# A change to a kernel

A Trainium2 kernel in raw Bass. Each change is traced through the code before it is run; then its result is given, and at the end why.

## The inputs

The reference program's inputs, by name, type and shape:

~~~text
L0_attn_x: float32 [2, 2048, 256]
L0_attn_Wq: float32 [256, 256]
L0_attn_Wk: float32 [256, 256]
L0_attn_Wv: float32 [256, 512]
L0_attn_Wg: float32 [256, 512]
L0_attn_Wgk1: float32 [256, 16]
L0_attn_Wgk2: float32 [16, 256]
L0_attn_bgk2: float32 [256]
L0_attn_Wo: float32 [512, 256]
L0_attn_g_norm_weight: float32 [128]
L0_ffn_Wr: float32 [256, 8]
L0_ffn_W1: float32 [8, 256, 384]
L0_ffn_W2: float32 [8, 384, 256]
L0_ffn_W3: float32 [8, 256, 384]
L1_attn_ln_gamma: float32 [256]
L1_attn_ln_beta: float32 [256]
L1_attn_W_in: float32 [256, 1024]
L1_attn_conv_w: float32 [512, 1, 4]
L1_attn_conv_b: float32 [512]
L1_attn_A_log: float32 [16]
L1_attn_B_mat: float32 [16, 512]
L1_attn_C_mat: float32 [512, 16]
L1_attn_D_vec: float32 [512]
L1_attn_Wd: float32 [512, 512]
L1_attn_bd: float32 [512]
L1_attn_W_out: float32 [512, 256]
L1_ffn_Wq: float32 [2048, 256]
L1_ffn_keys: float32 [8, 128, 2, 128]
L1_ffn_W_in: float32 [512, 256]
L1_ffn_W_out: float32 [256, 512]
L1_ffn_in_a: float32 [4096, 256]
L1_ffn_in_b: float32 [4096, 512]
L1_ffn_out_a: float32 [4096, 512]
L1_ffn_out_b: float32 [4096, 256]
L2_attn_W_ret: float32 [256, 256]
L2_attn_b_ret: float32 [256]
L2_attn_ln1_scale: float32 [256]
L2_attn_ln1_bias: float32 [256]
L2_attn_W1: float32 [256, 1024]
L2_attn_b1: float32 [1024]
L2_attn_W2: float32 [1024, 256]
L2_attn_b2: float32 [256]
L2_attn_ln2_scale: float32 [256]
L2_attn_ln2_bias: float32 [256]
L2_ffn_k0: bool [512, 1024]
L2_ffn_k1: bool [1024, 1024]
L2_ffn_k2: bool [1024, 256]
L2_ffn_s0: float32 []
L2_ffn_s1: float32 []
L2_ffn_s2: float32 []
L3_attn_q_proj_weight: float32 [256, 256]
L3_attn_k_proj_weight: float32 [256, 256]
L3_attn_v_proj_weight: float32 [256, 256]
L3_attn_o_proj_weight: float32 [256, 256]
L3_ffn_theta: float32 [256, 256]
L3_ffn_phi: float32 [256, 256]
L3_ffn_theta_noise: float32 [256, 256]
L3_ffn_phi_noise: float32 [256, 256]
~~~

## The kernel

This version passes the check below. Parts that the changes do not touch are left out, as marked.

~~~python
from contextlib import ExitStack
import concourse.bass as bass
from concourse import mybir
ALU = mybir.AluOpType
ACT = mybir.ActivationFunctionType
F32 = mybir.dt.float32
F32R = mybir.dt.float32r
BF16 = mybir.dt.bfloat16
U32 = mybir.dt.uint32
I32 = mybir.dt.int32
U8 = mybir.dt.uint8
AX = mybir.AxisListType
T = 4096
NB = 8
BW = 512
# ... lines 16 to 19 left out
class Step:
    def __init__(self, sem, by=1):
        self.sem, self.by, self.n, self.at, self.known = sem, by, 0, {}, False
    def tick(self, *key):
        self.n += self.by
        self.at[key] = self.n
        return self.sem, self.by
    def has(self, *key):
        if not self.known or any(isinstance(k, int) and k < 0 for k in key):
            return self.sem, self.at.get(key, 0) if self.known else 0
        return self.sem, self.at[key]
    def now(self):
        return self.sem, self.n
    def total(self):
        return self.sem, max(self.at.values(), default=0)
# ... lines 35 to 41 left out
        self.tiles, self.slot, self.before, self.empty = tiles, {}, {}, {}
# ... lines 43 to 57 left out
    def tile(self, *key):
        return self.tiles[self.slot.get(key, 0)]
    def emptied(self, step, *key):
        if (step, key) not in self.empty.setdefault(key, []):
            self.empty[key].append((step, key))
        return step.tick(*key)
class Mute:
    def then_inc(self, *_):
        return self
# ... lines 67 to 75 left out
    def wait_ge(self, sem, value):
        if self.eng is not None and value > self.seen.get(id(sem), 0):
            self.seen[id(sem)] = value
            self.eng.wait_ge(sem, value)
# ... lines 80 to 124 left out
def build(nc, d, out):
    ctx = ExitStack()
    with ctx:
# ... lines 128 to 145 left out
        PS = [PAIR[i // 2][:, i % 2, :] for i in range(8)]
# ... lines 147 to 178 left out
            dve.tensor_copy(onesr[:, :], onesm[:, 0:1]).then_inc(*K.dve.tick("ones"))
# ... lines 180 to 243 left out
        def in_turn(gens, beside=None):
            beside = beside or iter(())
# ... lines 246 to 258 left out
        def norm_all(S, ps, sqs, ready, xn):
# ... lines 260 to 262 left out
            def dve_all(dve, beside=None):
                in_turn([dve_norm(dve, S, ps, (n,), both(xT, n), both(xn, n), [], rstd[n % 4]) for n in range(NB)],
                        beside)
# ... lines 266 to 274 left out
        def layer0():
# ... lines 276 to 288 left out
            QK = sb("QK", [128, 4, BW])
# ... lines 290 to 352 left out
            LN, AT, FF = stage("ln0"), stage("gla"), stage("moe")
            psa, psf = banks(PS[0:4]), banks(PS[4:8])
            pe_all, dve_all, act_all = norm_all(LN, psf, [t_[:, i:i + 2, :] for t_ in (QK, ob) for i in (0, 2)],
# ... lines 356 to 383 left out
            def pe_attn(pe):
# ... lines 385 to 459 left out
                pe.wait_ge(*W0.total())
# ... lines 461 to 510 left out
            def pe_route(pe):
                pe.wait_ge(*W0.total())
# ... lines 513 to 597 left out
            def dve_attn(dve):
# ... lines 599 to 607 left out
                def decays(n, j):
                    dve.wait_ge(*AT.dve.has("gk", n, j))
                    dve.wait_ge(*AT.act.has("ln", n, j))
                    dve.tensor_tensor(exb[j][:, :], exb[j][:, :], exa[j][:, :], ALU.subtract).then_inc(*AT.dve.tick("sub", n, j))
# ... lines 612 to 616 left out
                    dve.tensor_tensor(dv[j], cv[j], cv[j][:, :, 63:64].broadcast_to([128, 4, 128]), ALU.subtract).then_inc(
# ... lines 618 to 642 left out
                    dve.tensor_copy(kt[c % 2][:, :], psa.tile("kt", n, c)[:, 0:256]).then_inc(*psa.emptied(AT.dve, "kt", n, c))
# ... lines 644 to 727 left out
            def dve_route(dve):
# ... lines 729 to 743 left out
                dve.tensor_tensor(w8[:, 0, :], m8[:, :, 1], m8[:, :, 0], ALU.subtract).then_inc(*FF.dve.tick("w0"))
# ... lines 745 to 759 left out
            def dve_places(dve):
# ... lines 761 to 782 left out
                dve.tensor_tensor(pflat, iflat, counts, ALU.subtract).then_inc(*FF.dve.tick("pos0"))
# ... lines 784 to 803 left out
                hi, lo, flat = phi[:, :, 0], plo[:, :, 0], posf[:, :, :].rearrange("p s c -> p (s c)")
                dve.tensor_scalar(hi, flat, 1 / 128, 63.5 / 128, ALU.mult, ALU.subtract).then_inc(*FF.dve.tick("hi0"))
                own()
                dve.tensor_scalar(hi, hi, 12582912.0, None, ALU.add).then_inc(*FF.dve.tick("hi1"))
                own()
                dve.tensor_scalar(hi, hi, 12582912.0, None, ALU.subtract).then_inc(*FF.dve.tick("phi"))
                own()
                dve.scalar_tensor_tensor(out=lo, in0=hi, scalar=-128.0, in1=flat, op0=ALU.mult, op1=ALU.add).then_inc(
                    *FF.dve.tick("plo"))
            def dve_moe(dve):
                dve_places(dve)
                yield
                for b in range(2 * NC // HOT):
# ... lines 817 to 819 left out
                    dve.tensor_tensor(hi1[b % 2], iot[:, None, 0:TILES].broadcast_to([128, HOT, TILES]),
                                      phi[:, ms, :].broadcast_to([128, HOT, TILES]), ALU.is_equal).then_inc(*FF.dve.tick("hi", b))
# ... lines 822 to 877 left out
            def act_attn(act):
                def decays(n, j):
                    act.wait_ge(*AT.dve.has("q", n - 1, j))
                    act.wait_ge(*W0.total())
# ... lines 882 to 900 left out
                def values(n, c):
                    act.wait_ge(*AT.pe.has("o", *back(n, c, 2)))
                    act.wait_ge(*AT.pe.has("v", n, c))
                    act.activation(vt[c % 2][:, :], psa.tile("v", n, c)[:, :], ACT.Copy).then_inc(*psa.emptied(AT.act, "v", n, c))
                def outputs(n, c):
                    act.wait_ge(*AT.pe.has("wo", n - 1, 1))
                    act.wait_ge(*AT.pe.has("o", n, c))
                    act.activation(ob[:, :, c * 128:(c + 1) * 128], psa.tile("o", n, c)[:, :].rearrange("p (h t) -> p h t", h=4),
                                   ACT.Copy).then_inc(*psa.emptied(AT.act, "o", n, c))
# ... lines 910 to 980 left out
            def act_moe(act):
                yield from delay(2 * NC // HOT + 1 + BEFORE)
                def columns(i):
                    act.wait_ge(*FF.pe.has("g", i - 2))
                    act.wait_ge(*FF.pe.has("xT", i))
                    act.activation(xsT[i % 2][:, :, :].rearrange("p a b -> p (a b)"), psf.tile("xT", i)[:, 0:256],
                                   ACT.Copy).then_inc(*psf.emptied(FF.act, "xT", i))
# ... lines 988 to 1007 left out
            def pool_moe(pool):
# ... lines 1009 to 1018 left out
                for b in range(2 * NC // HOT):
                    c = b * HOT % NC
                    pool.wait_ge(*FF.dve.has("hi", b))
# ... lines 1022 to 1024 left out
                pool.wait_ge(*ROWS.total())
# ... lines 1026 to 1038 left out
                for y in YSO:
                    pool.wait_ge(*y.total())
# ... lines 1041 to 1078 left out
        def layer1():
# ... lines 1080 to 1125 left out
            LN, SW, MA, PR = stage("ln1"), stage("keys"), stage("mamba"), stage("peer")
# ... lines 1127 to 1147 left out
            def pe_keys(pe):
                for _ in range(10):
                    yield
                pe.wait_ge(*W1K.total())
# ... lines 1152 to 1160 left out
            def act_keys(act):
                for _ in range(10):
                    yield
                for kk in range(2):
                    for g in range(4):
                        act.wait_ge(*SW.pe.has("ws", kk, g))
                        act.activation(WS[:, kk, g * 512:(g + 1) * 512], psk.tile("ws", kk, g)[:, :], ACT.Copy).then_inc(
# ... lines 1168 to 1183 left out
            def pe_mamba(pe):
                pe.wait_ge(*W1M.total())
# ... lines 1186 to 1265 left out
            def pe_peer(pe):
                for t in range(2):
                    yield from pe_route(pe, t)
                def first_half(t):
# ... lines 1270 to 1276 left out
                    pe.wait_ge(*W1P.total())
                    pe.wait_all(psk.freed("hid", t))
                    chain(pe, p[:, :], [(xn[:, k, ts], Pi[:, k, :]) for k in range(2)]).then_inc(*PR.pe.tick("hid", t))
                def finish(t):
                    p = psk.fill("peer", t)
                    pe.wait_ge(*PR.act.has("hgT", t))
                    pe.wait_all(psk.freed("peer", t))
                    for m in range(2):
                        ms = slice(m * 128, (m + 1) * 128)
                        chain(pe, p[:, ms], [(Po[:, k, ms], hgT[:, k * 128:(k + 1) * 128]) for k in range(4)], stop=False)
                        for h in range(8):
                            pe.wait_ge(*PR.act.has("dg", t, h))
                            pe.matmul(p[:, ms], GB[:, h, 512 + m * 128:640 + m * 128], dg[h], start=False, stop=h == 7,
                                      skip_group_check=True).then_inc(*PR.pe.tick("oacc", t, m, h))
# ... lines 1291 to 1319 left out
            def dve_mamba(dve):
# ... lines 1321 to 1341 left out
                dve.wait_ge(*W1M.total())
# ... lines 1343 to 1500 left out
            def dve(dve):
                in_turn([dve_norm(dve, LN, psm, (n,), both(xT, n), both(xn, n), [], root[n]) for n in range(NB)], no_keys())
                dve.wait_ge(*LN.dve.has(NB - 1, "rstd"))
                dve.wait_ge(*LN.act.has(NB - 1, "var"))
# ... lines 1505 to 1511 left out
            def act_mamba(act):
                for n in range(NB):
# ... lines 1514 to 1527 left out
                    for i in range(5):
                        yield from at.to(AT["ae"][i])
                        if i == 0:
# ... lines 1531 to 1533 left out
                            act.activation(Bx[:, :], psm.tile("B", n)[:, :], ACT.Copy).then_inc(*psm.emptied(MA.act, "B", n))
# ... lines 1535 to 1569 left out
            def act_peer(act):
                for _ in range(8):
                    yield
                def first_half(t):
                    act.wait_ge(*PR.dve.has("lin", t - 1, 7))
                    act.wait_ge(*PR.pe.has("xt", t))
                    act.activation(xt_[:, :], psk.tile("xt", t)[:, 0:256], ACT.Copy).then_inc(*psk.emptied(PR.act, "xt", t))
                def diagonals(t):
                    act.wait_ge(*PR.pe.has("hgT", t))
                    for h in range(8):
                        act.wait_ge(*PR.dve.has("lin2", t, h if h < 4 else 7))
                        act.wait_ge(*PR.pe.has("oacc", t - 1, 1, h))
                        act.activation(dg[h], ident[:, :], ACT.Copy, scale=lin[:, 8 + h:9 + h]).then_inc(*PR.act.tick("dg", t, h))
                first_half(0)
                for t in range(NT):
# ... lines 1585 to 1597 left out
                    act.activation(hgT[:, :], psk.tile("hgT", t)[:, :], ACT.Copy).then_inc(*psk.emptied(PR.act, "hgT", t))
# ... lines 1599 to 1604 left out
            def act(act):
# ... lines 1606 to 1608 left out
                act.wait_ge(*W1M.total())
                act.activation(sA[:, :], Al[:, :], ACT.Exp).then_inc(*MA.act.tick("A0"))
                act.wait_ge(*MA.act.has("A0"))
                act.activation(sA[:, :], sA[:, :], ACT.Copy, scale=-0.5).then_inc(*MA.act.tick("A"))
# ... lines 1613 to 1618 left out
            def pool(pool):
                pool.wait_ge(*LN.pe.total())
                pool.wait_ge(*SW.pe.total())
# ... lines 1622 to 1632 left out
        def layer2():
# ... lines 1634 to 1668 left out
            LN, SG, RT, BN = stage("ln2"), stage("signs"), stage("reten"), stage("binary")
# ... lines 1670 to 1686 left out
            def pe_mean(pe, S, key):
                p = psr.fill(*key, "mu")
                pe.wait_ge(*K.dve.has("ones"))
# ... lines 1690 to 1701 left out
            def dve_mean(dve, S, key, src, xa_, free):
                dve.wait_all(free)
                dve.wait_ge(*S.pe.has(*key, "mu"))
                dve.tensor_tensor(xa_, src, psr.tile(*key, "mu")[:, None, :].broadcast_to([128, 2, BW]), ALU.subtract).then_inc(
# ... lines 1706 to 1736 left out
            def dve_signs0(dve):
                dve.wait_ge(*WK0.total())
                for k in range(2):
                    dve.tensor_tensor(K0[:, k, :], raw0[:, k, :], raw0[:, 2 + k, :], ALU.subtract).then_inc(*SG.dve.tick("K0", k))
            def dve_signs1(dve, ks):
                dve.wait_ge(*WK1.total())
                for k in ks:
                    dve.tensor_scalar(K1[:, k, :], raw[:, k, :], 2.0, -1.0, ALU.mult, ALU.add).then_inc(*SG.dve.tick("K1", k))
            def dve_signs2(dve):
                dve.wait_ge(*WK2.total())
# ... lines 1747 to 1752 left out
            def pe_reten(pe):
                def sig(n):
                    for m in range(2):
                        ms = slice(m * 128, (m + 1) * 128)
                        p = psr.fill("sig", n, m)
                        pe.wait_ge(*W2R.total())
# ... lines 1759 to 1854 left out
            def dve_reten(dve):
# ... lines 1856 to 1873 left out
                dve.tensor_tensor(W1l[:, :, :].rearrange("p a b -> p (a b)"), W1_,
                                  W1h[:, :, :].rearrange("p a b -> p (a b)").bitcast(F32), ALU.subtract).then_inc(*RT.dve.tick("W1"))
                for n in range(NB):
# ... lines 1877 to 1882 left out
                    if n == 0:
                        dve.wait_ge(*RT.act.has("W2"))
                        dve.tensor_tensor(W2l[:, :, :].rearrange("p a b -> p (a b)"), W2_,
                                          W2h[:, :, :].rearrange("p a b -> p (a b)").bitcast(F32), ALU.subtract).then_inc(*RT.dve.tick("W2"))
# ... lines 1887 to 1895 left out
                    def low(k):
                        dve.wait_ge(*RT.dve.has("n1", n, "out", k))
                        dve.wait_ge(*RT.act.has("n1", n, "high", k))
                        dve.tensor_tensor(sql[:, k, :], h_[:, k, :], sqh[:, k, :].bitcast(F32), ALU.subtract).then_inc(
# ... lines 1900 to 1906 left out
                    for m in range(8):
                        yield from at.to(AT["fl"] + m // 2)
                        dve.wait_ge(*RT.act.has("f", n, m))
                        dve.tensor_tensor(fr[m % 2][:, 1, :], bh[:, m % 2, :], fr[m % 2][:, 0, :].bitcast(F32), ALU.subtract).then_inc(
# ... lines 1911 to 1988 left out
            def act_reten(act):
# ... lines 1990 to 1996 left out
                act.wait_ge(*W2R.total())
                sig(0)
                act.wait_ge(*W2U.total())
                act.activation(W1h[:, :, :].rearrange("p a b -> p (a b)"), W1_, ACT.Copy).then_inc(*RT.act.tick("W1"))
                act.wait_ge(*W2D.total())
                act.activation(W2h[:, :, :].rearrange("p a b -> p (a b)"), W2_, ACT.Copy).then_inc(*RT.act.tick("W2"))
# ... lines 2003 to 2035 left out
            def act_binary(act):
                act.wait_ge(*BN.dve.has("s2"))
                act.wait_ge(*LN.dve.has(1, "bc"))
# ... lines 2039 to 2066 left out
            def pool(pool):
                def split_x(n):
                    pool.wait_ge(*BN.dve.has("xa", n))
                    pool.tensor_tensor(xa[:, 1, :, :], xr2(n), xa[:, 0, :, :].bitcast(F32), ALU.subtract).then_inc(
                        *BN.pool.tick("xa", n))
                split_x(0)
                for n in range(NB):
                    for m in range(8):
                        pool.wait_ge(*RT.dve.has("W1"))
                        pool.wait_ge(*BN.act.has("f1", n, m))
                        pool.tensor_tensor(f1[:, 1, m, :], fa[:, m % 3, :], f1[:, 0, m, :].bitcast(F32), ALU.subtract).then_inc(
# ... lines 2078 to 2080 left out
                    for m in range(8):
                        pool.wait_ge(*BN.dve.has("f2", n, m))
                        pool.tensor_tensor(f2[m % 2][:, 1, :], fa[:, (m + 2) % 3, :], f2[m % 2][:, 0, :].bitcast(F32),
                                           ALU.subtract).then_inc(*BN.pool.tick("f2", n, m))
                layer_end(pool, *names)
            return {"pe": pe, "dve": dve, "act": act, "pool": pool, "sp": sp}
        def layer3():
# ... lines 2088 to 2103 left out
            Va = sb("Va", [128, 16, 288])
            osb, On, inv = (sb(n_, [128, BW]) for n_ in ("osb", "On", "inv"))
# ... lines 2106 to 2108 left out
            hi, lo = ([sb(f"{n_}{i}", [128, BW], F32R) for i in range(3)] for n_ in ("hi", "lo"))
# ... lines 2110 to 2114 left out
            NQ, NJ = 4, 8
            TURN = 16
# ... lines 2117 to 2119 left out
            LN, WT, PH, PP, MN = stage("ln3"), stage("weights"), stage("phase"), stage("prep"), stage("attn")
            psx, po = banks(PS[0:7]), banks([PS[7]])
            pe_all, dve_all, act_all = norm_all(LN, psx, [b_[:, :, :] for b_ in bi], lambda n: [], xn)
            phase_done = ("phase", NB - 1, 1)
            def sp(sp):
                sp.dma_start(WQK[:, :, :, :], d["aWqk"]).then_inc(*W3A.tick("aWqk"))
                sp.dma_start(Wvn[:, :, :], d["aWv"]).then_inc(*W3A.tick("aWv"))
                sp.wait_ge(*WT.dve.has("WoP0"))
                for j in range(4):
                    sp.dma_start(WoP[32 * j:32 * j + 16, :, :], d["aWo"][:, j, :, :]).then_inc(*W3O.tick(j))
                for i, n_ in enumerate(("theta", "theta_noise", "phi", "phi_noise")):
                    sp.dma_start(th4[i][:, :, :], d[n_]).then_inc(*W3T.tick(n_))
                def result(n):
                    sp.wait_ge(*XT.has("attn", 4 * (n // 4) + 3, n % 4, 1))
                    sp.dma_start(both(out, n), both(xT, n)).then_inc(*OUT.tick(n))
                def place(j, n):
# ... lines 2136 to 2142 stand in the diff
                                r = 64 * col + 32 * pr + 16 * hh
                                for from_, o_ in places:
                                    o_ += 64 * hh
                                    sp.dma_start(to[j % 2][o_:o_ + 16, pr, bs].bitcast(F32), from_[at(j, n)][r:r + 16, :].bitcast(F32)).then_inc(
                                        *PL[at(j, n)].tick(j, n, col, pr, o_))
                def shift(j, n):
                    sp.wait_ge(*PP.dve.has("max", j, n))
                    for pr in range(2):
                        for hh in range(2):
                            row = QS[j % 2][64 * hh + 48:64 * hh + 49, pr, n * BW:(n + 1) * BW].bitcast(F32)
# ... lines 2153 to 2155 left out
                for u in range(NJ * NQ + 2):
                    if u < NJ * NQ:
# ... lines 2158 to 2164 left out
                sp.wait_ge(*OUT.total())
            def nothing(chunks):
                for _ in range(chunks):
                    yield
            PHASE, PROJECT, SEEK, VALUES, ATTEND = (0.0, 0.055), (0.2, 0.3), 1.0, (4.2, 0.12), 6.0
            def at_pace(chunks, step):
                for _ in chunks:
                    yield step
            def everything(qk, phase, prep, v, main, last):
                def seek():
                    for u in range(NJ * NQ):
                        yield from at_pace(prep(*divmod(u, 4)), (u % 4 + 1) / (8 * (u % 4) + 10))
                    yield from at_pace(last(), 0.1)
                def attend():
                    for u in range(NJ * NQ):
                        yield from at_pace(main(*divmod(u, 4)), (u % 4 + 1) / (12 * (u % 4) + 13))
                def project():
                    for n in range(2):
                        qk(0, n)
                        yield
                return on_clock((PHASE[0], at_pace(phase(), PHASE[1])), (PROJECT[0], at_pace(project(), PROJECT[1])), (SEEK, seek()),
                                (VALUES[0], at_pace(v(), VALUES[1])), (ATTEND, attend()))
            def beside(n, step):
                return {1: "qk", 2: "max"}.get(step)
            def at(j, n):
                return (4 * j + n) % 3
# ... lines 2191 to 2194 left out
            def placed_before(j, n):
                return placed(*divmod(4 * j + n - 3, 4))
            def preceding(j, n):
                return (j, n - 1) if n else (j - 1, NQ - 1)
            def ahead(j, n):
                return divmod(4 * j + n + 2, 4)
            class Tail:
                def __init__(self):
                    self.gen = iter(())
                def step(self):
                    next(self.gen, None)
                def drain(self):
                    for _ in self.gen:
                        pass
            def pe_phase(pe):
                for n in range(NB):
                    for m in range(2):
                        ms = slice(m * 128, (m + 1) * 128)
                        for i in range(2):
                            p = psx.fill("phase", n, m, i)
                            pe.wait_ge(*WT.act.has("TR", i))
                            pe.wait_ge(*LN.dve.has(n, "bc"))
                            pe.wait_all(psx.freed("phase", n, m, i))
# ... lines 2218 to 2220 left out
            def pe_v(pe, b):
                for kt in range(0, 16, 2):
                    p = psx.fill("v", b, kt)
                    pe.wait_ge(*LN.dve.has(b * 4 + kt // 4, "bc"))
                    pe.wait_all(psx.freed("v", b, kt))
# ... lines 2226 to 2228 left out
                    m.then_inc(*PP.pe.tick("v", b, kt))
                    yield
            def pe_qk(pe, j, n):
                bs = slice(j // 4 * SEQ + n * BW, j // 4 * SEQ + (n + 1) * BW)
                p = psx.fill("qk", j, n)
                pe.wait_ge(*WT.dve.has("quarter"))
                pe.wait_ge(*LN.dve.has(j // 4 * 4 + n, "bc"))
                pe.wait_all(psx.freed("qk", j, n))
                chain(pe, p[:, :], [(WQK[:, k, j % 4, :], xn[:, k, bs]) for k in range(2)]).then_inc(*PP.pe.tick("qk", j, n))
            def pe_max(pe, j, n):
                p = psx.fill("max", j, n)
                pe.wait_ge(*PP.dve.has("mxs", j, 1, n))
                pe.wait_all(psx.freed("max", j, n))
                pe.matmul(p[0:16, 0:128], mz[n % 2][:, :, :, :].rearrange("p a b c -> p (a b c)"), identb[:, :], start=True, stop=True,
                          skip_group_check=True).then_inc(*PP.pe.tick("max", j, n))
            def pe_prep(pe, j, n):
                Q, K = QS[j % 2], KS[j % 2]
                step = 0
                for pr in range(2):
                    for qt in range(4 * n, 4 * n + 4):
                        qs = slice(qt * 128, (qt + 1) * 128)
                        for c in range(n + 1):
                            w = min(512, (qt + 1) * 128 - c * 512)
                            pe.wait_ge(*placed(j, n))
                            p = [psx.fill("s", j, pr, qt, c, hh) for hh in range(2)]
                            for hh in range(2):
                                rs = slice(64 * hh, 64 * hh + 48)
                                pe.wait_all(psx.freed("s", j, pr, qt, c, hh))
                                chain(pe, p[hh][:, 0:w], [(Q[rs, pr, qs], K[rs, pr, c * 512:c * 512 + w])]).then_inc(
                                    *PP.pe.tick("s", j, pr, qt, c, hh))
                            yield
                            step += 1
                            also = beside(n, step)
                            if also == "qk" and ahead(j, n)[0] < NJ:
                                pe_qk(pe, *ahead(j, n))
                            if also == "max" and preceding(j, n)[0] >= 0:
                                pe_max(pe, *preceding(j, n))
                            if also:
                                yield
            def pe_last(pe):
                pe_max(pe, NJ - 1, NQ - 1)
                yield
            def pe_main(pe, j, n, tail, v):
                g = j % 4
                Q, K = QS[j % 2], KS[j % 2]
                def pv(n, kt, off):
                    o_ = po.fill("o", j, n) if kt == 0 else po.tile("o", j, n)
                    if kt == 0:
                        pe.wait_all(po.freed("o", j, n))
                    pe.wait_ge(*PP.act.has("v", j // 4, 14))
                    pe.wait_ge(*(MN.pool.has("causal", j, n, kt, 1) if kt >= 4 * n else MN.act.has("s2", j, n, kt, 1, 1)))
                    for hd in range(4):
                        h = 4 * g + hd
                        m = pe.matmul(o_[32 * hd:32 * hd + 32, off:BW], Va[:, kt, h * 17:h * 17 + 32],
                                      Pb[2 * (kt % 2) + hd // 2][:, hd % 2, off:BW], start=kt == 0, stop=kt == 4 * n + 3,
# ... lines 2284 to 2289 stand in the diff
                    chain(pe, p[:, :], [(selS[:, :, :].rearrange("p a b -> p (a b)"), osb[:, :])]).then_inc(*MN.pe.tick("sum", j, n))
                    yield from nothing(5)
                    for m in range(2):
                        p = psx.fill("attn", j, n, m)
                        pe.wait_ge(*MN.pool.has("on", j, n))
                        pe.wait_all(psx.freed("attn", j, n, m))
                        chain(pe, p[:, :], [(WoP[:, g, m * 128:(m + 1) * 128], On[:, :])]).then_inc(*MN.pe.tick("out", j, n, m))
                        yield
                before = None
                for kt in range(4 * n + 4):
                    off = max(0, (kt - 4 * n) * 128)
                    for pr in range(2):
                        s2 = [psx.fill("s2", j, n, kt, pr, hh) for hh in range(2)]
                        pe.wait_ge(*shifted(j, n))
                        pe.wait_ge(*XT.has(*phase_done))
                        for hh in range(2):
                            rs = slice(64 * hh, 64 * hh + 49)
                            pe.wait_all(psx.freed("s2", j, n, kt, pr, hh))
                            chain(pe, s2[hh][:, off:BW], [(K[rs, pr, kt * 128:(kt + 1) * 128],
                                                           Q[rs, pr, n * BW + off:(n + 1) * BW])]).then_inc(
                                *MN.pe.tick("s2", j, n, kt, pr, hh))
                        yield
                        tail.step()
                        if pr == 1 and before is not None:
                            pv(n, *before)
                            if kt % 2 and kt > 2:
                                next(v, None)
                            yield
                    before = (kt, off)
                yield
                pv(n, *before)
                for _ in v:
                    pass
                tail.drain()
                tail.gen = finish(n)
                yield
            def pe(pe):
                pe.wait_ge(*W3A.total())
                pe.wait_ge(*W3O.total())
                tail = Tail()
                def phase():
                    yield from nothing(TURN)
                    yield from pe_phase(pe)
                pe_all(pe, everything(lambda j, n: pe_qk(pe, j, n), phase, lambda j, n: pe_prep(pe, j, n), lambda: pe_v(pe, 0),
                                    lambda j, n: pe_main(pe, j, n, tail, pe_v(pe, 1) if (j, n) == (3, 3) else iter(())), lambda: pe_last(pe)))
                tail.drain()
            def dve_start(dve):
                dve.memset(WoP[:, :, :], 0.0).then_inc(*WT.dve.tick("WoP0"))
                dve.tensor_copy(selS[:, :, :], ident[:, :].rearrange("p (j c) -> p j c", j=4)[:, :, 16:17].broadcast_to([128, 4, 32]))
                dve.wait_ge(*W3A.total())
                dve.tensor_scalar(WQK[:, :, :, 0:64], WQK[:, :, :, 0:64], 0.25, None, ALU.mult).then_inc(*WT.dve.tick("quarter"))
            def dve_weights(dve):
                for _ in range(6):
                    yield
                dve.wait_ge(*W3T.total())
                for i, (a0, b0, off) in enumerate(((0, 1, 0.25), (2, 3, 0.0))):
                    t0, t1 = th4[a0][:, :, :], th4[b0][:, :, :]
                    dve.wait_ge(*WT.dve.has("t8", i - 1))
                    dve.tensor_tensor(t0, t0, t1, ALU.add).then_inc(*WT.dve.tick("t0", i))
                    yield
                    dve.wait_ge(*WT.dve.has("t0", i))
                    dve.tensor_scalar(t1, t0, 0.15915494309189535, off, ALU.mult, ALU.add).then_inc(*WT.dve.tick("t1", i))
                    dve.wait_ge(*WT.dve.has("t1", i))
                    dve.tensor_copy(ki[:, :, :], t1).then_inc(*WT.dve.tick("ki", i))
                    dve.wait_ge(*WT.dve.has("ki", i))
                    dve.tensor_copy(kf[:, 0, :, :], ki[:, :, :]).then_inc(*WT.dve.tick("kf", i))
                    yield
                    dve.wait_ge(*WT.dve.has("kf", i))
                    dve.tensor_tensor(t1, t1, kf[:, 0, :, :], ALU.subtract).then_inc(*WT.dve.tick("t2", i))
                    dve.wait_ge(*WT.dve.has("t2", i))
                    dve.tensor_scalar(kf[:, 1, :, :], t1, -0.5, -1.0, ALU.is_lt, ALU.mult)
                    dve.tensor_scalar(t1, t1, 0.5, None, ALU.is_gt).then_inc(*WT.dve.tick("t3", i))
                    yield
                    dve.wait_ge(*WT.dve.has("t3", i))
                    dve.tensor_tensor(t1, t1, kf[:, 1, :, :], ALU.add).then_inc(*WT.dve.tick("t4", i))
                    dve.wait_ge(*WT.dve.has("t4", i))
                    dve.tensor_tensor(t1, t1, kf[:, 0, :, :], ALU.add).then_inc(*WT.dve.tick("t5", i))
                    yield
                    if off:
                        dve.wait_ge(*WT.dve.has("t5", i))
                        dve.tensor_scalar(t0, t0, 1.5707963267948966, None, ALU.add).then_inc(*WT.dve.tick("t5b", i))
                    dve.wait_ge(*WT.dve.now())
                    dve.scalar_tensor_tensor(out=t0, in0=t1, scalar=-6.28125, in1=t0, op0=ALU.mult, op1=ALU.add).then_inc(
                        *WT.dve.tick("t6", i))
                    yield
                    dve.wait_ge(*WT.dve.has("t6", i))
                    dve.scalar_tensor_tensor(out=t0, in0=t1, scalar=-0.0019353071795864769, in1=t0, op0=ALU.mult,
                                             op1=ALU.add).then_inc(*WT.dve.tick("t7", i))
                    dve.wait_ge(*WT.dve.has("t7", i))
                    dve.tensor_scalar(t0, t0, 3.1415925, -3.1415925, ALU.min, ALU.max).then_inc(*WT.dve.tick("t8", i))
            def dve_phase(dve):
                for n in range(NB):
                    for m in range(2):
                        yield from nothing(3)
                        dve.wait_ge(*PH.act.has("sqrt", n, m))
                        dve.wait_ge(*x_before(n))
# ... lines 2386 to 2396 stand in the diff
                dve.tensor_reduce(mz[n % 2][:, pr, :, :], pm[:, 2 * pr:2 * pr + 2, 4 * n:4 * n + 4, :], AX.X, ALU.max,
                                  negate=True).then_inc(*PP.dve.tick("mxs", j, pr, n))
            def dve_max(dve, j, n):
                dve.wait_ge(*shifted(*divmod(4 * j + n - 2, 4)))
                dve.wait_ge(*PP.pe.has("max", j, n))
                dve.tensor_copy(ms[n % 2][:, :], psx.tile("max", j, n)[0:16, 0:128]).then_inc(*psx.emptied(PP.dve, "max", j, n))
            def dve_prep(dve, j, n):
                step = 0
                for pr in range(2):
                    for qt in range(4 * n, 4 * n + 4):
                        for c in range(n + 1):
                            w = min(512, (qt + 1) * 128 - c * 512)
                            dve.wait_ge(*PP.dve.has("pm0"))
                            dve.wait_ge(*PP.dve.has("mxs", j - 1, pr, n))
                            for hh in range(2):
                                dve.wait_ge(*PP.pe.has("s", j, pr, qt, c, hh))
                                p, m = psx.tile("s", j, pr, qt, c, hh)[:, 0:w], pm[:, 2 * pr + hh, qt, c:c + 1]
                                if c < n:
                                    v = dve.tensor_reduce(m, p, AX.X, ALU.max)
                                else:
                                    dve.wait_ge(*WT.pool.has("past"))
                                    v = dve.tensor_tensor_reduce(out=p, in0=p, in1=past[:, 512 - w:512], scale=1.0, scalar=-3.0e38,
                                                                 op0=ALU.add, op1=ALU.max, accum_out=m)
                                v.then_inc(*psx.emptied(PP.dve, "s", j, pr, qt, c, hh))
                            if (qt, c) == (4 * n + 3, n):
                                dve_maxima(dve, j, n, pr)
# ... lines 2423 to 2430 stand in the diff
                                yield
            def dve_last(dve):
                dve_max(dve, NJ - 1, NQ - 1)
                yield
# ... lines 2435 to 2441 stand in the diff
                        xs_ = blk(xT, m, 4 * b + n)
                        dve.tensor_tensor(xs_, xs_, psx.tile("attn", j, n, m)[:, :], ALU.add).then_inc(
                            *x_add(psx, 4 * b + n, "attn", j, n, m))
                        yield
                for kt in range(4 * n + 4):
                    for pr in range(2):
                        yield
                        tail.step()
                        if pr == 1 and kt:
                            if kt % 2 and kt > 2:
                                next(v, None)
                            yield
                yield
                for _ in v:
                    pass
                tail.drain()
                tail.gen = finish(n)
                yield
            def dve(dve):
                dve_start(dve)
                dve.memset(pm[:, :, :, :], -3.0e38).then_inc(*PP.dve.tick("pm0"))
                tail = Tail()
# ... lines 2464 to 2470 stand in the diff
                for _ in range(6):
                    yield
                for i in range(2):
                    for _ in range(5):
                        yield
                    act.wait_ge(*WT.dve.has("t8", i))
                    act.activation(TR[i][:, :, :], th4[2 * i][:, :, :], ACT.Sin).then_inc(*WT.act.tick("TR", i))
            def act_phase(act):
                for n in range(NB):
                    for m in range(2):
                        q = 2 * n + m
                        for i in range(2):
                            act.wait_ge(*XT.has("phase", *((q - 3) // 2, (q - 3) % 2)))
                            act.wait_ge(*PH.pe.has("phase", n, m, i))
                            act.activation(tmp[2 * (q % 3) + i], psx.tile("phase", n, m, i)[:, :], ACT.Square).then_inc(
                                *psx.emptied(PH.act, "phase", n, m, i))
                        yield from nothing(2)
                        act.wait_ge(*PH.pool.has("sum", n, m))
                        act.activation(tmp[2 * (q % 3)], tmp[2 * (q % 3)], ACT.Sqrt).then_inc(*PH.act.tick("sqrt", n, m))
                        yield from nothing(2)
            def act_v(act, b):
                for kt in range(0, 16, 2):
                    act.wait_ge(*PP.pool.has("Va1"))
                    act.wait_ge(*MN.pe.has("pv", 4 * b - 1, 3, kt + 1))
                    act.wait_ge(*PP.pe.has("v", b, kt))
                    for i in range(2):
                        a = act.activation(Va[:, kt + i, 0:272].rearrange("p (h c) -> p h c", c=17)[:, :, 0:16],
                                           psx.tile("v", b, kt)[:, 256 * i:256 * i + 256].rearrange("p (h c) -> p h c", c=16), ACT.Copy)
                    a.then_inc(*psx.emptied(PP.act, "v", b, kt))
                    yield
# ... lines 2501 to 2507 stand in the diff
                    also = beside(n, step)
                    if also == "qk" and ahead(j, n)[0] < NJ:
                        act_qk(act, *ahead(j, n))
                    if also:
                        yield
# ... lines 2513 to 2518 stand in the diff
                    act.wait_ge(*MN.act.has("sum", j, n))
                    act.activation(inv[:, :], inv[:, :], ACT.Exp, scale=-1.0).then_inc(*MN.act.tick("inv", j, n))
                    yield
                if (j, n) == (0, 0):
                    act.preload_act_table_set(LN_EXP)
                for kt in range(4 * n + 4):
                    off = max(0, (kt - 4 * n) * 128)
                    for pr in range(2):
                        P_ = Pb[2 * (kt % 2) + pr]
                        act.wait_ge(*XT.has(*phase_done))
                        act.wait_ge(*(MN.pe.has("pv", j, n, kt - 2) if kt > 1 else MN.pe.has("pv", j, n - 1, 4 * n - 2 + kt)
                                      if n else MN.pe.has("pv", j - 1, 3, 14 + kt)))
                        for hh in range(2):
                            act.wait_ge(*MN.pe.has("s2", j, n, kt, pr, hh))
                            act.activation(P_[:, hh, off:BW], psx.tile("s2", j, n, kt, pr, hh)[:, off:BW], ACT.Exp).then_inc(
                                *psx.emptied(MN.act, "s2", j, n, kt, pr, hh))
                        yield
                        tail.step()
                        if pr == 1 and kt:
                            if kt % 2 and kt > 2:
                                next(v, None)
                            yield
# ... lines 2541 to 2550 stand in the diff
                tail = Tail()
                def phase():
                    yield from act_weights(act)
                    yield from act_phase(act)
                act_all(act, everything(lambda j, n: act_qk(act, j, n), phase, lambda j, n: act_prep(act, j, n), lambda: act_v(act, 0),
                                    lambda j, n: act_main(act, j, n, tail, act_v(act, 1) if (j, n) == (3, 3) else iter(())), lambda: nothing(1)))
                tail.drain()
            def pool_phase(pool):
                for n in range(NB):
                    for m in range(2):
                        s0, s1 = tmp[2 * ((2 * n + m) % 3)], tmp[2 * ((2 * n + m) % 3) + 1]
                        yield
# ... lines 2563 to 2589 stand in the diff
                pool.affine_select(out=past[:, 384:512], in_=past[:, 384:512], compare_op=ALU.is_ge, fill=NEG, base=0,
                                   pattern=[[-1, 128]], channel_multiplier=1).then_inc(*WT.pool.tick("past"))
                for i in range(2):
                    pool.memset(QS[i][:, :, :].bitcast(F32), 0.0)
                    pool.memset(KS[i][:, :, :].bitcast(F32), 1.0).then_inc(*WT.pool.tick(f"KS{i}"))
# ... lines 2595 to 2604 stand in the diff
            for layer in layers:
                layer["pe"](pe)
        def dve_program(dve):
            dve_start(dve)
            for layer in layers:
                layer["dve"](dve)
        def act_program(act):
            act_start(act)
            for layer in layers:
                layer["act"](act)
        def pool_program(pool):
# ... lines 2616 to 2624 left out
        for step in [s for st in stages.values() for s in st.steps()] + list(loads.values()) + [XT]:
            step.n, step.known = 0, True
# ... lines 2627 to 2631 left out
        def _(eng):
            pe_program(tensor_engine(nc, eng))
        @block.vector
        def _(eng):
            dve_program(vector_engine(nc, eng))
        @block.scalar
        def _(eng):
            act_program(scalar_engine(nc, eng))
        @block.gpsimd
        def _(eng):
            pool_program(pool_engine(nc, eng))
        @block.sync
        def _(eng):
            sp_program(sync_engine(nc, eng))
def layout(i):
# ... lines 2647 to 2651 left out
    def pv(*vs):
# ... lines 2653 to 2655 left out
    def vec(width, *vs):
        cols, n = pv(*vs)
# ... lines 2658 to 2715 left out
~~~

## The check

Each version is built for the chip and then run in the instruction-level simulator with its race detector on. The run must end, and the outputs must be finite and agree with the reference within bounds. A version can fail by a data race, a semaphore race, a deadlock, NaN or inf, wrong values, a read of memory that it has not written, or a refusal by the build. The simulator fills memory that was never written with NaN and refuses most reads of bytes that still belong to an earlier tile. The race detector takes semaphore waits and drains, with what follows from them, as order. Queue order serves between TensorE's matmuls and transposes, except in the row-tile case below; on another engine it does not order a compute instruction's write after an earlier compute instruction's read, whatever the distance. It also counts as data races, when nothing orders them, two engines on one PSUM bank and 32-partition quadrant, reads included; two matmuls from different row tiles of one tiling mode into one bank and quadrant; and two Pool instructions in which different Q7 cores both read or both write the same 16 partitions, the cores being counted from each operand's start partition. A wait on an engine's compute instruction covers its earlier compute instructions. Most reads of SBUF or PSUM bytes last written under another tensor's name are refused, padding included.

## Change 1, to the kernel above

~~~diff
--- before.py
+++ after.py
@@ -2136,7 +2136,7 @@
                     bs = slice(n * BW, (n + 1) * BW)
                     sp.wait_ge(*WT.pool.has(f"KS{j % 2}"))
                     sp.wait_ge(*MN.pe.has("s2", j - 2, 3, 4 * n + 3, 1, 1))
-                    sp.wait_ge(*PP.dve.has("qk", j, n))
+                    sp.wait_ge(*PP.pool.has("qk", j, n))
                     for col, to, places in ((1, KS, ((hi, 0), (hi, 16), (lo, 32))), (0, QS, ((hi, 0), (lo, 16), (hi, 32)))):
                         for pr in range(2):
                             for hh in range(2):
@@ -2284,6 +2284,7 @@
                                       skip_group_check=True)
                     m.then_inc(*MN.pe.tick("pv", j, n, kt))
                 def finish(n):
+                    yield
                     p = psx.fill("sum", j, n)
                     pe.wait_ge(*MN.act.has("o", j, n))
                     pe.wait_all(psx.freed("sum", j, n))
@@ -2386,11 +2387,6 @@
                         dve.tensor_tensor(blk(xT, m, n), blk(xT, m, n), tmp[2 * ((2 * n + m) % 3)], ALU.add).then_inc(
                             *x_add(None, n, "phase", n, m))
                         yield
-            def dve_qk(dve, j, n):
-                dve.wait_ge(*placed_before(j, n))
-                dve.wait_ge(*PP.act.has("hi", j, n))
-                dve.tensor_tensor(lo[at(j, n)][:, :], psx.tile("qk", j, n), hi[at(j, n)][:, :].bitcast(F32), ALU.subtract).then_inc(
-                    *psx.emptied(PP.dve, "qk", j, n))
             def dve_maxima(dve, j, n, pr):
                 dve.wait_ge(*PP.dve.now())
                 dve.wait_ge(*PP.pe.has("max", *divmod(4 * j + n - 2, 4)))
@@ -2423,8 +2419,6 @@
                             yield
                             step += 1
                             also = beside(n, step)
-                            if also == "qk" and ahead(j, n)[0] < NJ:
-                                dve_qk(dve, *ahead(j, n))
                             if also == "max" and preceding(j, n)[0] >= 0:
                                 dve_max(dve, *preceding(j, n))
                             if also:
@@ -2435,7 +2429,7 @@
             def dve_main(dve, j, n, tail, v):
                 def finish(n):
                     b = j // 4
-                    yield from nothing(5)
+                    yield from nothing(6)
                     for m in range(2):
                         dve.wait_ge(*MN.pe.has("out", j, n, m))
                         dve.wait_ge(*x_before(4 * b + n))
@@ -2464,7 +2458,7 @@
                 def phase():
                     yield from dve_weights(dve)
                     yield from dve_phase(dve)
-                dve_all(dve, everything(lambda j, n: dve_qk(dve, j, n), phase, lambda j, n: dve_prep(dve, j, n), lambda: nothing(8),
+                dve_all(dve, everything(lambda j, n: None, phase, lambda j, n: dve_prep(dve, j, n), lambda: nothing(8),
                                     lambda j, n: dve_main(dve, j, n, tail, nothing(8) if (j, n) == (3, 3) else iter(())), lambda: dve_last(dve)))
                 tail.drain()
             def act_weights(act):
@@ -2501,7 +2495,9 @@
             def act_qk(act, j, n):
                 act.wait_ge(*placed_before(j, n))
                 act.wait_ge(*PP.pe.has("qk", j, n))
-                act.activation(hi[at(j, n)][:, :], psx.tile("qk", j, n), ACT.Copy).then_inc(*PP.act.tick("hi", j, n))
+                act.activation(hi[at(j, n)][:, :], psx.tile("qk", j, n), ACT.Copy)
+                act.activation(lo[at(j, n)][:, :].bitcast(F32), psx.tile("qk", j, n), ACT.Copy).then_inc(
+                    *psx.emptied(PP.act, "qk", j, n))
             def act_prep(act, j, n):
                 for step in range(1, 8 * n + 9):
                     yield
@@ -2513,6 +2509,9 @@
             def act_main(act, j, n, tail, v):
                 def finish(n):
                     act.wait_ge(*MN.pool.has("on", *((j, n - 1) if n else (j - 1, 3))))
+                    act.wait_ge(*MN.pe.has("pv", j, n, 4 * n + 3))
+                    act.activation(osb[:, :], po.tile("o", j, n)[:, :], ACT.Copy).then_inc(*po.emptied(MN.act, "o", j, n))
+                    yield from nothing(2)
                     act.wait_ge(*MN.pe.has("sum", j, n))
                     act.activation(inv[:, :], psx.tile("sum", j, n), ACT.Ln).then_inc(*psx.emptied(MN.act, "sum", j, n))
                     yield
@@ -2541,10 +2540,7 @@
                 yield
                 for _ in v:
                     pass
-                act.wait_ge(*MN.pool.has("on", *((j, n - 1) if n else (j - 1, 3))))
-                act.wait_ge(*MN.pe.has("pv", j, n, 4 * n + 3))
                 tail.drain()
-                act.activation(osb[:, :], po.tile("o", j, n)[:, :], ACT.Copy).then_inc(*po.emptied(MN.act, "o", j, n))
                 tail.gen = finish(n)
                 yield
             def act(act):
@@ -2563,27 +2559,45 @@
                         pool.wait_ge(*PH.act.has("phase", n, m, 1))
                         pool.tensor_tensor(s0, s0, s1, ALU.add).then_inc(*PH.pool.tick("sum", n, m))
                         yield from nothing(3)
-            def pool_main(pool, j):
-                def divide(j, n):
-                    if j < 0:
-                        return
+            def pool_qk(pool, j, n):
+                pool.wait_ge(*PP.act.has("qk", j, n))
+                pool.tensor_tensor(lo[at(j, n)][:, :], lo[at(j, n)][:, :].bitcast(F32), hi[at(j, n)][:, :].bitcast(F32),
+                                   ALU.subtract).then_inc(*PP.pool.tick("qk", j, n))
+            def pool_prep(pool, j, n):
+                for step in range(1, 8 * n + 9):
+                    yield
+                    also = beside(n, step)
+                    if also == "max" and ahead(j, n)[0] < NJ:
+                        pool_qk(pool, *ahead(j, n))
+                    if also:
+                        yield
+            def pool_main(pool, j, n, tail, v):
+                def finish(n):
+                    yield from nothing(4)
                     pool.wait_ge(*MN.pe.has("out", *preceding(j, n), 1))
                     pool.wait_ge(*MN.act.has("inv", j, n))
                     pool.tensor_tensor(On[:, :], osb[:, :], inv[:, :], ALU.mult).then_inc(*MN.pool.tick("on", j, n))
-                for n in range(NQ):
-                    if n:
-                        divide(*preceding(j, n))
-                    for kt in range(4 * n, 4 * n + 4):
-                        off = (kt - 4 * n) * 128
-                        for pr in range(2):
+                    yield
+                for kt in range(4 * n + 4):
+                    off = (kt - 4 * n) * 128
+                    for pr in range(2):
+                        if kt >= 4 * n:
                             P_ = Pb[2 * (kt % 2) + pr][:, :, off:off + 128]
                             pool.wait_ge(*MN.act.has("s2", j, n, kt, pr, 1))
                             pool.affine_select(out=P_, in_=P_, compare_op=ALU.is_ge, fill=0.0, base=0, pattern=[[0, 2], [1, 128]],
                                                channel_multiplier=-1).then_inc(*MN.pool.tick("causal", j, n, kt, pr))
-                        if kt == 0:
-                            divide(*preceding(j, n))
-                if j == NJ - 1:
-                    divide(j, NQ - 1)
+                        yield
+                        tail.step()
+                        if pr == 1 and kt:
+                            if kt % 2 and kt > 2:
+                                next(v, None)
+                            yield
+                yield
+                for _ in v:
+                    pass
+                tail.drain()
+                tail.gen = finish(n)
+                yield
             def pool(pool):
                 pool.memset(past[:, :], 0.0).then_inc(*WT.pool.tick("past0"))
                 pool.wait_ge(*WT.pool.has("past0"))
@@ -2595,10 +2609,15 @@
                 pool.wait_ge(*WT.act.total())
                 pool.wait_ge(*LN.pe.total())
                 pool.memset(Va[:, :, :], 1.0).then_inc(*PP.pool.tick("Va1"))
-                for _ in pool_phase(pool):
+                tail = Tail()
+                def phase():
+                    yield from nothing(TURN)
+                    yield from pool_phase(pool)
+                for _ in everything(lambda j, n: pool_qk(pool, j, n), phase, lambda j, n: pool_prep(pool, j, n), lambda: nothing(8),
+                                    lambda j, n: pool_main(pool, j, n, tail, nothing(8) if (j, n) == (3, 3) else iter(())),
+                                    lambda: nothing(1)):
                     pass
-                for j in range(NJ):
-                    pool_main(pool, j)
+                tail.drain()
             return {"pe": pe, "dve": dve, "act": act, "pool": pool, "sp": sp}
         layers = [layer0(), layer1(), layer2(), layer3()]
         def pe_program(pe):
~~~

### Trace

1. The hunks in order.
 - `sp` place: the wait becomes `PP.pool.has("qk", j, n)`.
 - PE `finish`: one leading `yield`.
 - `dve_qk` goes, with its call in `dve_prep` and in `everything`. DVE `finish` has `nothing(6)` for 5.
 - `act_qk`: two Copies from the qk bank, to `hi` and to raw `lo`; the second empties the bank. The `"hi"` tick goes.
 - ACT `finish`: the copy of PS[7] to `osb` moves in from the end of `act_main`, then `nothing(2)`.
 - Pool: new `pool_qk` and `pool_prep`. `pool_main` is now per (j, n) with a tail, run through `everything`.

2. Names of ticks. `psx.emptied(PP.act, "qk", j, n)` calls `step.tick(*key)`, so `PP.act.has("qk", j, n)` exists. `PP.pool.tick("qk", j, n)` is made for all 32 units: (0,0) and (0,1) by `project`, the rest by `ahead` in `pool_prep`. The printed reader of `PP.act "hi"` was `dve_qk`, which is gone. `PP.pool` already carried `"Va1"`, and one engine increments it.

3. Data of `lo` and `hi`, slots (4j+n)%3. ACT waits `placed_before` and `PP.pe "qk"`, then writes both. The tick on the second Copy covers the first. Pool waits for it, computes `lo - hi` in place and ticks; SP waits for that and reads both. Unit 3 (slot 0) is written after the DMAs of unit 0, which followed Pool's unit 0, so no earlier Pool read of `hi` stays open. The chain closes for unit 31 too (slot 1, after unit 28).

4. Legality and values. Pool touches only SBUF here, and the Trainium skill's PSUM page bars it only from PSUM. The operands all start at partition 0 over 128 partitions, so each Q7 core keeps its own 16. ACT reads one PSUM bank and writes 512 fp32 to SBUF. `lo` first holds plain fp32 through `bitcast(F32)`; Pool reads it as F32 and writes F32R, as the deleted DVE line did. The residual is the same.

5. Does ACT's first write of `lo` race with an older user of those bytes? It follows `PP.pe "qk"` for (0,0), which follows `LN.dve.has(0, "bc")`, hence the earlier DVE work. Allocation and `layer_end` are left out. No printed line gives another owner.

6. Chunk counts, since the engines must merge the generators alike.
 - Phase: `act_weights` is 6 + 2·5 = 16. `dve_weights` is 6 + 2·5 = 16. Pool has `nothing(TURN)` = 16. Then Pool 1 + 3, ACT 2 + 2, DVE 3 + 1 per (n, m).
 - Prep: 8n+8 steps plus two `beside` chunks, so 10 for n=0 and 34 for n=3. `pool_prep` gives the same.
 - Main: 2(4n+4) + (4n+3) + 2 = 12n+13, so 13 for n=0 and 49 for n=3. `pool_main` gives the same.
 - v is 8, last is 1.

7. Tail steps, counted from the first `tail.step()` of the next main.
 - ACT: step 1 copies `osb`; `nothing(2)` spends steps 1 and 2; step 3 is Ln; step 4 is Exp.
 - PE: step 1 is empty, step 2 is the sum. Five yields end at steps 2 to 6; out m=0 at step 7, m=1 at step 8.
 - Pool: four yields, `on` at step 5.
 - DVE: six yields, adds at steps 7 and 8.
 Every wait looks at an equal or earlier step: sum(2) on o(1), Ln(3) on sum(2), `on`(5) on inv(4), out(7) on `on`(5), add(7) on out(7). The shortest main, n=0, has 4·2 = 8 steps, just enough. A middle main such as n=2 has 24. After (7,3) the printed PE, DVE, ACT and Pool programs end in `tail.drain()`.

8. PS[7]. Can PE restart it before the delayed copy? `pv` at kt=0 does `pe.wait_all(po.freed("o", j, n))`, which is ACT's copy. PE reaches it after tail step 4, the copy sits at ACT step 1, and of the new unit ACT needs only s2 (kt=0, pr=0), issued before. The first exps need `pv` 4n-2 of the unit before (14 at n=0), already issued. No cycle, and no shared bank.

9. `osb`, `inv`, `On`. ACT overwrites `osb` after `on` of the preceding unit, and it has waited the preceding `sum`, so PE's read is closed. `inv` follows in the same queue behind that wait. Pool rewrites `On` after `out(..., 1)` of the preceding unit. Pool's read of `osb` follows the `inv` tick, which covers the `osb` copy.

10. The ring of seven psx banks. After `sum` PE fills two s2, then s pairs and perhaps a qk; the seventh later fill needs sum's bank. ACT reaches Ln at step 3 needing sum and s2 already issued, so PE merely waits. qk is emptied at ACT's step 1 position and does not wait for Pool's qk of that unit.

11. Pool order. `pool_qk` stands at prep step 2, ACT's at step 1. Its wait leads to `placed_before`, unit u-1 for ahead u+2. Place (2,0) waits s2 of (0,3) at kt=3, near clock 12.7; prep (2,0) starts at 21. Causal masks are issued in the chunk of ACT's exps, and `pv` comes one kt later.

12. Start-up. `pool_qk(0,0)` stands behind `WT.act.total()` and `LN.pe.total()`. PE blocks on `placed(0,0)` at clock 1.0. `TR` 1 is issued at 16·0.055 = 0.88, so that part closes. For `LN.pe.total()`, `in_turn` and `norm_all` are left out. Already before the change ACT's first Sqrt, at 18·0.055 = 0.99, waited for Pool behind the same total. The new block comes 0.01 later on that clock, though on PE. No cycle shows in the printed lines.

13. SP `result(n)` now waits for an add one step later, still within the same main (8 steps at n=0). Its place in the loop is left out. The shift leaves at least the unit boundary intact.

14. Weighing. Data order, banks and operands close. The riskiest new access is ACT's raw write of `lo`, shared with Pool and the DMAs; `placed_before` with `PP.pool.has("qk", j, n)` closes it. The remaining doubt is a cycle at start-up or in SP through left-out lines. The forecast is a pass.

Verdict before the run: it passes the check (chance of passing: 84 in 100).

### Result

The version deadlocked.

~~~text
DeadlockException: Deadlock detected!
simulate(): machine quiescent with 61 timeline(s) still parked — deadlock:
  core 0 I-22587: parked on SemWait { wait: SyncWait { sync_type: semaphore, id: 234, ant_name: Some("prep_pe"), wait_mode: sem_ge_imm, wait_value: Some(3), wait_reg: None }, receive_overhead_ns: 11 }
  core 0 I-28946: parked on SemWait { wait: SyncWait { sync_type: semaphore, id: 233, ant_name: Some("phase_pool"), wait_mode: sem_ge_imm, wait_value: Some(1), wait_reg: None }, receive_overhead_ns: 8 }
  core 0 I-35387: parked on SemWait { wait: SyncWait { sync_type: semaphore, id: 222, ant_name: Some("ln3_pe"), wait_mode: sem_ge_imm, wait_value: Some(24), wait_reg: None }, receive_overhead_ns: 35 }
[cut]
~~~

## Trying a fix

The message, cut after three of 61 timelines, shows a start-up cycle. `ln3_pe >= 24` is Pool at `LN.pe.total()`, before its memset of `Va`. `phase_pool >= 1` is ACT's first Sqrt, waiting for Pool's sum. `prep_pe` counts `qk(0,0)`, `qk(0,1)`, then the first `s`, so 3 is DVE in `dve_prep`. PE runs the norm beside `everything`; with its norm ticks likely unfinished, it waits at `placed(0,0)`. That needs SP, whose new wait `PP.pool.has("qk", j, n)` needs `pool_qk(0,0)`, behind Pool's 24. Formerly DVE supplied the residual. The first `pool_qk` must precede the total. Only the `Va` memset uses these two Pool waits, and `act_v` needs `Va1` first at clock 4.2, so the trio belongs in Pool's values generator, without changing its eight chunks.

~~~diff
--- before.py
+++ after.py
@@ -2607,12 +2607,14 @@
                     pool.memset(QS[i][:, :, :].bitcast(F32), 0.0)
                     pool.memset(KS[i][:, :, :].bitcast(F32), 1.0).then_inc(*WT.pool.tick(f"KS{i}"))
-                pool.wait_ge(*WT.act.total())
-                pool.wait_ge(*LN.pe.total())
-                pool.memset(Va[:, :, :], 1.0).then_inc(*PP.pool.tick("Va1"))
+                def values():
+                    pool.wait_ge(*WT.act.total())
+                    pool.wait_ge(*LN.pe.total())
+                    pool.memset(Va[:, :, :], 1.0).then_inc(*PP.pool.tick("Va1"))
+                    yield from nothing(8)
                 tail = Tail()
                 def phase():
                     yield from nothing(TURN)
                     yield from pool_phase(pool)
-                for _ in everything(lambda j, n: pool_qk(pool, j, n), phase, lambda j, n: pool_prep(pool, j, n), lambda: nothing(8),
+                for _ in everything(lambda j, n: pool_qk(pool, j, n), phase, lambda j, n: pool_prep(pool, j, n), values,
                                     lambda j, n: pool_main(pool, j, n, tail, nothing(8) if (j, n) == (3, 3) else iter(())),
                                     lambda: nothing(1)):
~~~

Pool now issues both project units and the first sums without waiting for the norm. At 4.2 PE should be past its norm: the old version reached 24 while ACT stood at its first Sqrt. `values` still gives eight chunks, and ACT's first `Va1` wait falls at the same clock. The risks are some left-out access that leaned on Pool's early total, or a later cycle in SP that this one hid. Both look less likely than a pass. Chance of passing: 77 in 100.

The patched version passed the check.

The pass confirms that start-up no longer deadlocks and that no later cycle shows; the patched version was not run on a chip. The patch cures the fault and keeps all of the change, giving up only the early `Va` memset. "Only the `Va` memset uses these two Pool waits" is too strong: `pool_phase` stood behind them too, and whether it leaned on them was a guess at left-out lines, which the pass supports. "Without waiting for the norm" is also too strong: the project units and the first sums still follow the norm of their own blocks through `LN.dve.has(..., "bc")` on PE; as for the norm, the patch drops only their wait for the whole of `LN.pe.total()`.

## Why change 1 failed

The deciding rule comes from the code: each engine obeys its waits in program order, so a `total()` holds back everything behind it, whatever clock `everything` gives that work. Before the change no placement depended on Pool's qk, and Pool could stand at the total while PE went on.

A chip would hang too: the Trainium skill's page on debugging hangs lists unsatisfiable waits as a cause.

The trace in hindsight. Step 12 went wrong. It named the right pair, `LN.pe.total()` and `placed(0,0)`, then compared it with ACT's earlier wait for Pool's `sum` and ended "The new block comes 0.01 later on that clock, though on PE. No cycle shows". It assumed that PE's norm work was already issued, or that a block on PE was like one on ACT.

The difference is decisive: Pool was waiting for PE itself. `pe_all(pe, everything(...))` runs prep beside the norms, and the parked wait for `ln3_pe` at 24 shows that norm ticks were still missing. PE's own wait is not among the three printed; that it stood at `placed(0,0)` is read from the code, and the pass of the patch supports it. An ACT that stands still leaves PE free to issue them; a PE that stands still does not.

Step 2 rightly placed qk(0,0) and (0,1) in `project`, but it counted ticks only; step 12 set `pool_qk(0,0)` behind Pool's two waits and did not follow them to the end. Step 14 named a start-up cycle as part of the remaining doubt, which was right, but it looked for that cycle in left-out lines and still forecast a pass. The chunk counts in steps 6 and 7 recount correctly, and the patched version keeps them.

To carry over. When a stage moves to another engine, list every wait already standing ahead of it in that engine's program, above all a `total()` of an engine that now depends on the moved stage. If that engine merges the dependent wait with the work being totalled, follow the cycle to its end.
